# A change to a kernel

A Trainium2 kernel in raw Bass. Each change is traced through the code before it is run; then its result is given, and at the end why.

## The inputs

From the reference program:

~~~python
kernel_name = 'mk_adaln_d2_jaxref_r8_ab4df4'
~~~

The reference program's inputs, by name, type and shape:

~~~text
L0_attn_x: float32 [4, 1024, 128]
L0_attn_Wi: float32 [512, 128]
L0_attn_conv_w: float32 [256, 1, 4]
L0_attn_conv_b: float32 [256]
L0_attn_Wx: float32 [96, 256]
L0_attn_Wdt: float32 [256, 64]
L0_attn_bdt: float32 [256]
L0_attn_A_log: float32 [256, 16]
L0_attn_Dp: float32 [256]
L0_attn_Wo: float32 [128, 256]
L0_ffn_router_w: float32 [8, 128]
L0_ffn_w_gate: float32 [8, 256, 128]
L0_ffn_w_up: float32 [8, 256, 128]
L0_ffn_w_down: float32 [8, 128, 256]
L0_c: float32 [4, 128]
L0_wmod: float32 [128, 768]
L1_attn_W_in: float32 [128, 772]
L1_attn_conv_w: float32 [512, 4]
L1_attn_conv_b: float32 [512]
L1_attn_dt_bias: float32 [4]
L1_attn_A_log: float32 [4]
L1_attn_D: float32 [4]
L1_attn_rms_w: float32 [256]
L1_attn_W_out: float32 [256, 128]
L1_attn_ln_g: float32 [128]
L1_attn_ln_b: float32 [128]
L1_ffn_gate_w: float32 [8, 128]
L1_ffn_gate_b: float32 [8]
L1_ffn_expert_bias: float32 [8]
L1_ffn_w1: float32 [8, 128, 512]
L1_ffn_b1: float32 [8, 512]
L1_ffn_w2: float32 [8, 512, 128]
L1_ffn_b2: float32 [8, 128]
L1_c: float32 [4, 128]
L1_wmod: float32 [128, 768]
~~~

## The kernel

This version passes the check below. Parts that the changes do not touch are left out, as marked.

~~~python
from contextlib import ExitStack
import concourse.bass as bass
from concourse import mybir
ALU = mybir.AluOpType
ACT = mybir.ActivationFunctionType
F32 = mybir.dt.float32
BF16 = mybir.dt.bfloat16
F16 = mybir.dt.float16
AX = mybir.AxisListType.X
P = 128
NBATCH = 4
SEQ = 1024
# ... lines 13 to 15 left out
COL = 512
NCOL = SEQ // COL
TAPS = 4
PAD = TAPS - 1
# ... lines 20 to 22 left out
HALVES = D_IN // P
N0 = 16
RANK = 64
# ... lines 26 to 38 left out
               "fetched3 fetched4 fetched5 fetched6 fetched7 stored0 stored1")
ROUTE_SEMS = "step chosen_done counted marked taken split spot_step"
def mamba(nc, a, m):
    UNITS = 2 * N0
    TOTAL = NBATCH * UNITS
    BS, CS, BUS, HS, DS, XS = 4, 5, 5, 6, 5, 3
    LEAD = 3
    on_pool = lambda g: g % UNITS % 3 == 2
    vector_products = [0]
    pool_products = [0]
    for g in range(TOTAL):
        vector_products.append(vector_products[-1] + (0 if on_pool(g) else 2))
        pool_products.append(pool_products[-1] + (1 if on_pool(g) else 0))
    Z, XP = (5, 6, 8, 11), (4, 7, 10, 13)
    Z_SILU, X_SILU, LOW, V, SOFT, SUM, U = 12, 14, 16, 18, 23, 25, 27
    GATE, OUT, COUNT = (18, 1), (22, 2), (24, 5)
    MOMENTS, ROOT, SHIFT, HAT, TURN, BACK, LOGITS = 14, 15, 16, 25, (27, 29), (28, 30), 31
    CHAIN = 8
    halves = [(j, c) for c in range(NCOL) for j in range(HALVES)]
    half_of = lambda g: g % UNITS // N0
    kept_by_pool = lambda g: half_of(g) == 0 and on_pool(g)
    kept_by_act = lambda g: half_of(g) == 0 and not on_pool(g)
    act_kept, pool_kept = [0], [0]
# ... lines 62 to 68 stand in the diff
    ROWS, STORE_ROWS, LOAD_ROWS, WEIGH_OUT, FIRST_MOD, LAYER1 = 3, 11, 13, 17, 9, 4
    BLOCKS = 12
    CLEARED, FIRST_MOMENTS = 1, 2 + BT + 6
    SCALED = FIRST_MOMENTS + 2
    TAPPED = SCALED + TAPS
    DIAGONAL = TAPPED + HALVES
    OTHER_MOMENTS = DIAGONAL + TILES - BT + 6
    SHIFTED = OTHER_MOMENTS + 1
    MODULATED = SHIFTED + 7
    SILU_C, FIRST_ROOT, DECAY0, OTHER_ROOT, DECAY1 = 1, 3, 4, 6, 7
    def pieces(b, s):
        out = []
        if b == 0:
            if s == FIRST_MOD:
                out += [("columns", 0, 0)]
            if s == FIRST_LOW:
# ... lines 85 to 90 stand in the diff
        if s in Z:
            out += [("z", b, Z.index(s))]
        if b + 1 < NBATCH:
            if s in XP:
                out += [("x", b + 1, XP.index(s))]
            if LOW <= s < LOW + 2:
# ... lines 97 to 102 stand in the diff
            out += [("back", b - 1, BACK.index(s))]
        return out
    early_keys = [("turn", 0, 0), ("x", 0, 0), ("x", 0, 1), ("turn", 0, 1), ("low", 0, 0), ("v", 0, 0), ("v", 0, 1),
                  ("turn", 1, 0), ("turn", 1, 1), ("x", 0, 2), ("x", 0, 3), ("mod", 0, 0), ("mod", 0, 1), ("mod", 0, 2)]
    place, placed = {}, {}
    for key in early_keys:
        place[key] = len(place)
    for b in range(NBATCH):
        for s in range(UNITS):
            placed[b, s] = len(place)
            for key in pieces(b, s):
                place[key] = len(place)
    read = lambda *key: place[key] + 1
    with ExitStack() as ctx:
        sb = lambda name, shape, dt=F32: ctx.enter_context(nc.sbuf_tensor("ma_" + name, shape, dt))
        sem = lambda name: m.kept.enter_context(nc.semaphore("ma_" + name))
        y_ps = ctx.enter_context(nc.psum_tensor("y_ps", [P, HALVES, COL], F32))
        decay = [ctx.enter_context(nc.psum_tensor(f"decay_ps{i}", [P, COL], F32)) for i in range(DS)]
        piece = ctx.enter_context(nc.psum_tensor("piece_ps", [P, COL], F32))
        x_at = [sb(f"xp{i}", [P, HALVES, COL]) for i in range(XS)]
        xp = lambda b, c: x_at[(NCOL * b + c) % XS]
        sz = sb("sz", [P, HALVES, SEQ])
        delta = [sb(f"delta{r}", [P, HALVES, SEQ]) for r in range(2)]
        u = [sb(f"u{r}", [P, HALVES, SEQ]) for r in range(2)]
        low = sb("low", [RANK + 2 * N0, SEQ])
        row_b = [sb(f"row_b{i}", [P, COL]) for i in range(BS)]
        row_c = [sb(f"row_c{i}", [P, COL]) for i in range(CS)]
        bu = [sb(f"bu{i}", [P, HALVES, COL]) for i in range(BUS)]
        h = [sb(f"h{i}", [P, HALVES, COL]) for i in range(HS)]
        carry = sb("carry", [P, HALVES, N0])
        cT, scT = sb("cT", [P, 2, NBATCH]), sb("scT", [P, 2, NBATCH])
        dp0, rms = sb("dp0", [P, HALVES]), sb("rms", [P, HALVES])
        wo = sb("wo", [P, NBATCH, HALVES, P])
        hat = sb("hat", [P, BT, P])
        mean, var, shift = (sb(n, [P, BT]) for n in ("mean", "var", "shift"))
        rows = [nc.dram_tensor(f"bc_rows{b}", (2 * N0, SEQ), F32).ap() for b in range(NBATCH)]
        first_x, mod_loaded, taps_loaded, x_loaded, rest_loaded = (
# ... lines 140 to 150 stand in the diff
        loaded_b = [sem(f"loaded_b{i}") for i in range(BS)]
        loaded_c = [sem(f"loaded_c{i}") for i in range(CS)]
        block = ctx.enter_context(nc.Block())
        col = lambda c: slice(c * COL, (c + 1) * COL)
        both = lambda row: row[:].unsqueeze(1).broadcast_to([P, HALVES, COL])
        flat = lambda t: t[:].rearrange("p j t -> p (j t)")
        cw0, cw1 = (flat(delta[1])[:, i * TAPS * D_IN:(i + 1) * TAPS * D_IN].rearrange("p (k d) -> p k d", k=TAPS)
                    for i in range(2))
        wmod = [flat(u[1])[:, l * 6 * P:(l + 1) * 6 * P] for l in range(2)]
        win0, wout_raw = (flat(u[1])[:, 12 * P + i * D_IN:12 * P + (i + 1) * D_IN] for i in range(2))
        wout_raw = wout_raw.rearrange("p (j n) -> p j n", j=HALVES)
        modulation = m.gate[0:NBATCH].rearrange("b l g n d -> b (l g n) d")[:, 0:BLOCKS + 2, :]
        by_layer = modulation[:, 0:BLOCKS, :].rearrange("b (l j) d -> b l j d", l=2)
        ln_rows = m.lng_gate[0:NBATCH, 0:2, :]
        size = m.lnb_gate[0:NBATCH].rearrange("b (l g) d -> b l g d", l=2)
        xn = [h[0], h[HS - 1]]
        xn = [t[:].rearrange("p j (t d) -> p (j t) d", d=P) for t in xn]
        mean0, rstd0, tmp0, shift0 = m.weight[:, 0, :], m.weight[:, 1, :], m.mx[0][:, 0, :], m.mx[0][:, 1, :]
        first_banks = {("turn", 0, 0): (y_ps[:, 0, :], None), ("x", 0, 0): (decay[0][:], None),
                       ("x", 0, 1): (decay[1][:], None), ("turn", 0, 1): (decay[2][:], None),
                       ("low", 0, 0): (decay[3][:], None), ("v", 0, 0): (decay[4][:], None),
                       ("v", 0, 1): (piece[:], None), ("turn", 1, 0): (y_ps[:, 0, :], ("turn", 0, 0)),
                       ("turn", 1, 1): (y_ps[:, 1, :], None), ("x", 0, 2): (piece[:], ("v", 0, 1)),
                       ("x", 0, 3): (y_ps[:, 0, :], ("turn", 1, 0)), ("mod", 0, 0): (y_ps[:, 1, :], ("turn", 1, 1)),
                       ("mod", 0, 1): (piece[:], ("x", 0, 2)), ("mod", 0, 2): (y_ps[:, 0, :], ("x", 0, 3))}
        last_use = [("x", 0, 0), ("x", 0, 1), ("turn", 0, 1), ("low", 0, 0), ("v", 0, 0)]
        bank_of = lambda key: first_banks[key][0] if key in first_banks else piece[:]
        def delta_ready(engine, b, c):
# ... lines 179 to 185 stand in the diff
                sp.wait_ge(piece_read, read("low", b, NCOL - 1))
                sp.dma_start(rows[b], low[RANK:RANK + 2 * N0, :]).then_inc(stored, 16)
            def store_half(c):
                sp.wait_ge(piece_read, read("low", 0, c))
                sp.dma_start(rows[0][:, col(c)], low[RANK:RANK + 2 * N0, col(c)]).then_inc(stored, 16)
            def load_b(g):
                b, c, n = g // UNITS, half_of(g), g % N0
                if g < UNITS and n == 0:
                    sp.wait_ge(stored, 16 * (c + 1))
                elif g % UNITS == 0:
                    sp.wait_ge(stored, 16 * (b + 2))
                if g >= BS:
                    sp.wait_ge(bu_done, g - BS + 1)
                sp.dma_start(row_b[g % BS][:], rows[b][2 * n, col(c)].partition_broadcast(P)).then_inc(loaded_b[g % BS], 16)
            def load_c(g):
                b, c, n = g // UNITS, half_of(g), g % N0
                if g >= CS:
                    before = g - CS
                    sp.wait_ge(product_done, vector_products[before + 1])
                    if pool_products[before + 1]:
                        sp.wait_ge(pool_product_done, pool_products[before + 1])
                sp.dma_start(row_c[g % CS][:], rows[b][2 * n + 1, col(c)].partition_broadcast(P)
                             ).then_inc(loaded_c[g % CS], 16)
            def store_rows(b):
                sp.wait_ge(piece_read, read("back", b, 1))
# ... lines 211 to 228 left out
            load(m.ident[:], a["ident"], mod_loaded)
# ... lines 230 to 272 left out
            for g in range(TOTAL):
                b, s = g // UNITS, g % UNITS
                if g == FIRST_LOW + 4:
# ... lines 276 to 298 left out
        def _(pe):
            def project(bank, weights, b, c, taps):
                for k in taps:
                    mm = pe.matmul(bank, weights(k), m.hT[:, b, c * COL + k:c * COL + k + COL],
                                   start=(k == taps[0]), stop=(k == taps[-1]))
                return mm
            def wait_x(b, c):
                if b + c == 0:
                    pe.wait_ge(piece_read, read("x", 0, 1))
                else:
                    pe.wait_ge(silu_done, 2 * b + c)
            def columns(bank, l):
                for g in range(2):
                    for j in range(2):
                        mm = pe.matmul(bank[:, (2 * g + j) * NBATCH:(2 * g + j + 1) * NBATCH],
                                       wmod[l][:, (3 * g + j) * P:(3 * g + j + 1) * P], scT[:, l, :], start=True, stop=True)
                return mm
            def make(key, bank):
                kind, b, i = key
                if kind == "turn":
# ... lines 319 to 323 left out
                    for t in range(BT // 2):
                        mm = pe.transpose(bank[:, t * P:(t + 1) * P], source[:, i * (BT // 2) + t, :], m.ident[:])
                elif kind == "hat":
                    pe.wait_ge(hat_done, BT * (b + 2) + (i + 1) * (BT // 2))
                    for t in range(BT // 2):
                        mm = pe.transpose(bank[:, t * P:(t + 1) * P], hat[:, i * (BT // 2) + t, :], m.ident[:])
                elif kind == "back":
                    for t in range(i * (BT // 2), (i + 1) * (BT // 2)):
                        mm = pe.transpose(bank[:, t % (BT // 2) * P:(t % (BT // 2) + 1) * P],
                                          m.hT[:, b, PAD + t * P:PAD + (t + 1) * P], m.ident[:])
                elif kind == "x":
                    j, c = halves[i]
                    pe.wait_ge(piece_read, read("turn", b, c))
                    mm = project(bank, lambda k: m.wc0[:, k, j * P:(j + 1) * P], b, c, range(TAPS))
                elif kind == "z":
                    j, c = halves[i]
                    mm = project(bank, lambda k: m.wz0[:, j * P:(j + 1) * P], b, c, [PAD])
                elif kind == "low":
                    wait_x(b, i)
                    for j in range(HALVES):
                        mm = pe.matmul(bank[0:RANK + 2 * N0, :], m.wx[:, j, :], xp(b, i)[:, j, :], start=(j == 0),
                                       stop=(j == 1))
                elif kind == "v":
# ... lines 347 to 352 stand in the diff
                    for l in range(2):
                        mm = pe.matmul(bank[0:NBATCH, l * 2 * P:(l + 1) * 2 * P], scT[:, l, :], wmod[l][:, COL:6 * P],
                                       start=True, stop=True)
                else:
                    l = i // 2
                    mm = pe.matmul(bank[0:NBATCH, :], scT[:, l, :], wmod[l][:, 0:COL], start=True, stop=True)
                mm.then_inc(piece_done, 1)
            def skip(b, c):
                if b + c > 0:
                    pe.wait_ge(yg_done, 2 * b + c)
                else:
                    pe.wait_ge(piece_read, read("mod", 0, 2))
                    pe.wait_ge(prep, DIAGONAL)
                wait_x(b, c)
                for j in range(HALVES):
                    pe.matmul(y_ps[:, j, :], m.diagD0[:, j, :], xp(b, c)[:, j, :], start=True, stop=True)
            def add_state(g):
                if g % N0 == 0:
                    skip(g // UNITS, half_of(g))
                for j in range(HALVES):
                    if on_pool(g):
                        pe.wait_ge(pool_product_done, pool_products[g + 1])
                    else:
                        pe.wait_ge(product_done, vector_products[g] + j + 1)
                    mm = pe.matmul(y_ps[:, j, :], m.ident[:], h[g % HS][:, j, :], start=False, stop=True,
                                   skip_group_check=True)
                mm.then_inc(acc_done, 1)
            def project_out(b, c):
# ... lines 381 to 383 left out
                if c == 0:
                    pe.wait_ge(piece_read, placed[b, OUT[0]])
                elif b == 0:
                    pe.wait_ge(piece_read, placed[1, OUT[1]])
# ... lines 388 to 395 left out
            def logits(b):
                pe.wait_ge(piece_read, read("back", b, 1))
# ... lines 398 to 405 left out
            pe.wait_ge(mod_loaded, 48)
            columns(y_ps[:, 1, :], 0).then_inc(mod_done, 1)
            for key in early_keys:
                bank, before = first_banks[key]
                if before is not None:
                    pe.wait_ge(piece_read, read(*before))
                if key == ("x", 0, 0):
                    pe.wait_ge(prep, CLEARED)
                    pe.wait_ge(prep, TAPPED)
                if key == ("turn", 1, 1):
                    pe.wait_ge(prep, SCALED)
                if key == ("low", 0, 0):
                    pe.wait_ge(taps_loaded, 16 * 8)
                if key == ("mod", 0, 0):
                    pe.wait_ge(rest_loaded, 16 * 13)
                make(key, bank)
            for b in range(NBATCH):
                for s in range(UNITS):
                    if s == OUT[0]:
                        project_out(b, 0)
                    if b > 0 and s == OUT[1]:
                        project_out(b - 1, 1)
                    for key in pieces(b, s):
# ... lines 429 to 435 stand in the diff
                        logits(b - 1)
                    if b * UNITS + s >= 2:
                        add_state(b * UNITS + s - 2)
            add_state(TOTAL - 2)
            add_state(TOTAL - 1)
            project_out(NBATCH - 1, 1)
        @block.scalar
        def _(act):
            def soften(b, c):
                r = b % 2
                act.wait_ge(piece_read, read("v", b, 2 * c + 1))
                act.activation(u[r][:, :, col(c)], u[r][:, :, col(c)], ACT.Exp, scale=-1.0).then_inc(soft_step, 1)
            def soften_log(b, c):
                r = b % 2
                act.wait_ge(soft_step, 2 * b + c + 1)
                act.activation(u[r][:, :, col(c)], u[r][:, :, col(c)], ACT.Ln, bias=1.0).then_inc(ln_done, 1)
            def read_piece(key):
                kind, b, i = key
                bank = bank_of(key)
                act.wait_ge(piece_done, place[key] + 1)
                if kind in ("turn", "hat"):
                    sub = int(kind == "hat")
                    ins = act.activation(m.hT[:, b, PAD + i * COL:PAD + (i + 1) * COL], bank, ACT.Identity,
                                         bias=m.shift[:, 0, sub, b:b + 1], scale=m.scale[:, 0, sub, b:b + 1])
                elif kind == "back":
                    ins = act.activation(hat[:, i * (BT // 2):(i + 1) * (BT // 2), :],
                                         bank.rearrange("p (t d) -> p t d", t=BT // 2), ACT.Copy)
                elif kind == "x":
                    j, c = halves[i]
                    if 2 * b + c >= XS:
                        act.wait_ge(u_done, 2 * b + c - XS + 1)
                    ins = act.activation(xp(b, c)[:, j, :], bank, ACT.Identity if b + c > 0 else ACT.Silu,
                                         bias=m.cb0[:, j:j + 1])
                elif kind == "z":
                    j, c = halves[i]
                    ins = act.activation(sz[:, j, col(c)], bank, ACT.Copy)
                elif kind == "low":
                    if b > 0:
                        act.wait_ge(stored, 16 * (b + 1))
                    ins = act.activation(low[:, col(i)], bank[0:RANK + 2 * N0, :], ACT.Copy)
                elif kind == "v":
                    j, c = halves[i]
                    r = b % 2
                    if b == 1:
                        act.wait_ge(pool_prep, 10)
                    if b > 1:
# ... lines 482 to 487 stand in the diff
                    ins = act.activation(m.scale[:, 1], columns[:, :, 1, :], ACT.Identity, bias=1.0)
                elif i == 1:
                    two = bank[0:NBATCH, :].rearrange("b (l n d) -> b l n d", l=2, n=2)
                    act.activation(modulation[:, 4:6, :], two[:, 0], ACT.Copy)
                    ins = act.activation(modulation[:, 10:12, :], two[:, 1], ACT.Copy)
                else:
                    l = i // 2
                    ins = act.activation(modulation[:, 6 * l:6 * l + 4, :],
                                         bank[0:NBATCH, :].rearrange("b (n d) -> b n d", n=4), ACT.Copy)
                ins.then_inc(piece_read, 1)
            def state_decay(g, j):
                b, c, n = g // UNITS, half_of(g), g % N0
                s = 2 * g + j
                if n == 0 and j == 0:
                    delta_ready(act, b, c)
                if s == 0:
                    act.wait_ge(pool_prep, 1)
                if s < DS:
                    act.wait_ge(piece_read, read(*last_use[s]))
                else:
                    before, side = (s - DS) // 2, (s - DS) % 2
                    if on_pool(before):
# ... lines 510 to 512 left out
                    if kept_by_act(before):
                        act.activation(carry[:, side, before % N0:before % N0 + 1], decay[s % DS][:, COL - 1:COL], ACT.Copy
                                       ).then_inc(act_carry, 1)
                        act.wait_ge(act_carry, act_kept[before] + side + 1)
                act.activation(decay[s % DS][:], delta[b % 2][:, j, col(c)], ACT.Exp, scale=m.negA0[:, j, n:n + 1]
# ... lines 518 to 523 left out
            def make_hat(b, t):
                if t == 0:
# ... lines 526 to 528 left out
                    else:
                        act.wait_ge(piece_done, read("turn", 3, 1))
                act.activation(hat[:, t, :], m.X[:, b * BT + t, :], ACT.Identity, bias=shift[:, t:t + 1],
                               scale=var[:, t:t + 1]).then_inc(hat_done, 1)
            def make_first_hat(b, t):
                if t == 0:
                    act.wait_ge(prep, SHIFTED)
                    if b == 3:
                        act.wait_ge(piece_done, read("turn", 2, 1))
# ... lines 538 to 572 left out
            act.wait_ge(piece_read, read("x", 0, 3))
            xs = xp(0, 1)
            act.activation(xs[:], xs[:], ACT.Silu).then_inc(silu_done, 1)
            act.preload_act_table_set("natural_log_exp_and_others")
            for b in range(NBATCH):
                more = b + 1 < NBATCH
                for s in range(UNITS):
# ... lines 580 to 596 left out
                    if more and s == X_SILU:
                        act.wait_ge(piece_read, read("x", b + 1, 3))
                        for c in range(NCOL):
                            xs = xp(b + 1, c)
                            act.activation(xs[:], xs[:], ACT.Silu).then_inc(silu_done, 1)
                        act.preload_act_table_set("natural_log_exp_and_others")
                    if s == Z_SILU:
                        act.wait_ge(piece_read, read("z", b, 3))
                        for c in range(NCOL):
                            z = sz[:, :, col(c)]
                            act.activation(z, z, ACT.Silu).then_inc(z_silu_done, 1)
                        act.preload_act_table_set("natural_log_exp_and_others")
                    if b == 0 and s == ROWS:
                        act.wait_ge(rest_loaded, 16 * 13)
                        act.activation(m.negA1[:], m.negA1[:], ACT.Exp).then_inc(act_prep, 1)
                    if b == 0 and s == FIRST_SOFT:
                        soften(0, 1)
                    if b == 0 and s == FIRST_SOFT + 1:
                        soften_log(0, 1)
                    if more and s == SOFT:
                        for c in range(NCOL):
                            soften(b + 1, c)
                    if more and SOFT < s <= SOFT + 2:
# ... lines 620 to 629 stand in the diff
                pool.tensor_tensor(u[r][:, :, col(c)], delta[r][:, :, col(c)], xp(b, c)[:], ALU.mult).then_inc(u_done, 1)
            def make_bu(g):
                b, c = g // UNITS, half_of(g)
                pool.wait_ge(loaded_b[g % BS], 16 * (g // BS + 1))
                pool.wait_ge(u_done, 2 * b + c + 1)
                if g >= BUS:
                    pool.wait_ge(scan_done, 2 * (g - BUS) + 2)
                pool.tensor_tensor(bu[g % BUS][:], u[b % 2][:, :, col(c)], both(row_b[g % BS]), ALU.mult).then_inc(bu_done, 1)
            def times_c(g):
                n = g % N0
                pool.wait_ge(loaded_c[g % CS], 16 * (g // CS + 1))
                pool.wait_ge(scan_done, 2 * g + 2)
                hs = h[g % HS]
                if kept_by_pool(g):
                    pool.tensor_copy(carry[:, :, n:n + 1], hs[:, :, COL - 1:COL]).then_inc(pool_carry, 1)
                    pool.wait_ge(pool_carry, pool_kept[g + 1])
                pool.tensor_tensor(hs[:], hs[:], both(row_c[g % CS]), ALU.mult).then_inc(pool_product_done, 1)
            def moments(b):
                tiles = slice(b * BT, (b + 1) * BT)
                even, odd = m.stats[:, tiles, 1], m.stats[:, tiles, 4]
                pool.wait_ge(counted, BT * (b + 1))
                if b > 0:
                    pool.wait_ge(hat_done, BT * (b + 2))
# ... lines 653 to 665 left out
                pool.wait_ge(rstd_done, b + 1)
                pool.tensor_tensor(shift[:], mean[:], var[:], ALU.mult).then_inc(shift_done, 1)
            def prepare_layer1(i):
                if i == 0:
                    pool.wait_ge(rest_loaded, 16 * 13)
                if i < TAPS:
                    pool.tensor_tensor(m.wc1[:, i, :], m.win1[:, 0:D_IN], cw1[:, i, :], ALU.mult).then_inc(pool_prep, 1)
                elif i < TAPS + HALVES:
                    j = i - TAPS
                    pool.tensor_scalar(m.wout1[:, j, :], wout_raw[:, j, :], rms[:, j:j + 1], None, ALU.mult
                                       ).then_inc(pool_prep, 1)
                else:
                    pool.tensor_scalar(m.count128[:], m.count[:, 0:TILES], float(P), None, ALU.mult).then_inc(pool_prep, 1)
                    pool.tensor_tensor(m.gb1[:, 0, :], m.gb1[:, 0, :], m.gb1[:, 1, :], ALU.add).then_inc(pool_prep, 1)
                    pool.wait_ge(act_prep, DECAY1)
                    pool.tensor_scalar(m.negA1[:], m.negA1[:], -1.0, None, ALU.mult).then_inc(pool_prep, 1)
            def weigh_out(b):
                pool.wait_ge(rows_moved, 16 * 2)
                pool.tensor_tensor(wo[:, b], m.wo0[:], m.gate[:, 0, 0, b, :].unsqueeze(1).broadcast_to([P, HALVES, P]),
                                  ALU.mult).then_inc(wo_done, 1)
            pool.wait_ge(act_prep, DECAY0)
            pool.tensor_scalar(m.negA0[:], m.negA0[:], -1.0, None, ALU.mult).then_inc(pool_prep, 1)
            for g in range(LEAD):
# ... lines 689 to 702 stand in the diff
                    weigh_out(s - WEIGH_OUT)
                if g + LEAD < TOTAL:
                    make_bu(g + LEAD)
                if g > 0 and on_pool(g - 1):
                    times_c(g - 1)
                if b > 0:
                    if s == MOMENTS:
                        moments(b - 1)
                    if s == SHIFT:
                        make_shift(b - 1)
            if on_pool(TOTAL - 1):
                times_c(TOTAL - 1)
        @block.vector
        def _(dve):
            def scan(g, j):
                n = g % N0
                s = 2 * g + j
                dve.wait_ge(bu_done, g + 1)
                dve.wait_ge(decay_done, s + 1)
                d = decay[s % DS]
                if on_pool(g) and g >= HS:
                    dve.wait_ge(acc_done, g - HS + 1)
                past = 0.0
# ... lines 726 to 734 left out
            def times_c(g, j):
# ... lines 736 to 739 left out
                elif g in (0, HS - 1):
                    dve.wait_ge(piece_done, read("turn", min(g, 1), 1))
                dve.wait_ge(loaded_c[g % CS], 16 * (g // CS + 1))
                dve.tensor_tensor(h[g % HS][:, j, :], decay[s % DS][:], row_c[g % CS][:], ALU.mult).then_inc(product_done, 1)
            def gate(b, c):
                dve.wait_ge(acc_done, b * UNITS + (c + 1) * N0)
                dve.wait_ge(z_silu_done, 2 * b + c + 1)
                z = sz[:, :, col(c)]
                dve.tensor_tensor(z, y_ps[:], z, ALU.mult).then_inc(yg_done, 1)
            def make_first_delta():
                d = delta[0][:, :, col(0)]
                dve.wait_ge(ln_done, 1)
                dve.tensor_tensor(d, d, u[0][:, :, col(0)], ALU.add).then_inc(first_delta, 1)
# ... lines 753 to 763 left out
            def then_prep(ins):
                preps[0] += 1
                ins.then_inc(prep, 1)
# ... lines 767 to 786 left out
            def modulate_rows(i):
                gates = by_layer[:, :, 2:6:3, :]
                settle()
                if i == 0:
                    dve.wait_ge(piece_read, read("mod", 0, 2))
                    scales = by_layer[:, :, 1:6:3, :]
                    then_prep(dve.tensor_scalar(scales, scales, 1.0, None, ALU.add))
                elif i == 1:
                    then_prep(dve.tensor_scalar(size, gates, -1.0, 0.25, ALU.mult, ALU.max))
                elif i == 2:
                    then_prep(dve.scalar_tensor_tensor(size, gates, 1.0, size, ALU.mult, ALU.max))
                elif i == 3:
                    then_prep(dve.tensor_scalar(gates, gates, 0.0, 2.0, ALU.is_ge, ALU.mult))
                elif i == 4:
# ... lines 801 to 823 left out
            for j in range(HALVES):
                then_prep(dve.tensor_scalar(m.diagD0[:, j, :], m.ident[:], dp0[:, j:j + 1], None, ALU.mult))
# ... lines 826 to 832 left out
            dve.wait_ge(first_delta, 1)
            dve.tensor_tensor(u[0][:, :, col(0)], delta[0][:, :, col(0)], xp(0, 0)[:], ALU.mult).then_inc(u_done, 1)
# ... lines 835 to 863 left out
def route(nc, a, m, layer):
# ... lines 865 to 872 left out
    own_marks = lambda g: sum(2 if q in by_act else 3 for q in range(g))
    with ExitStack() as ctx:
        sb = lambda name, shape, dt=F32: ctx.enter_context(nc.sbuf_tensor(tag + name, shape, dt))
        sem = lambda name: m.kept.enter_context(nc.semaphore(tag + name))
# ... lines 877 to 902 left out
        if layer == 0:
# ... lines 904 to 908 left out
            moment_step, root_step, hat_done, act_hat_done, turned, written, lg_done, back_done, back_read = (
                sem(n) for n in "moment_step root_step hat_done act_hat_done turned written lg_done back_done "
# ... lines 911 to 913 left out
        def _(pe):
            if layer == 0:
                for r in range(2):
                    pe.wait_ge(hat_done if r else act_hat_done, HALF)
                    for t in range(HALF):
                        tr = pe.transpose(hat_ps[r][:, t * P:(t + 1) * P], hat[:, r * HALF + t, :], m.ident[:])
# ... lines 920 to 926 left out
                for r in range(2):
                    for t in range(r * HALF, (r + 1) * HALF):
                        tr = pe.transpose(hat_ps[r][:, t % HALF * P:(t % HALF + 1) * P],
                                          m.hT[:, LAST, PAD + t * P:PAD + (t + 1) * P], m.ident[:])
# ... lines 931 to 946 left out
        def _(act):
            if layer == 0:
# ... lines 949 to 960 left out
                for r in range(2):
                    act.wait_ge(back_done, r + 1)
                    act.activation(hat[:, r * HALF:(r + 1) * HALF, :], hat_ps[r][:].rearrange("p (t d) -> p t d", t=HALF),
                                   ACT.Copy).then_inc(back_read, 1)
# ... lines 965 to 974 left out
        def _(dve):
            steps = m.route_steps
            def step_of(ins):
                steps[0] += 1
                ins.then_inc(step, 1)
            def settle():
                dve.wait_ge(step, steps[0])
            def then(ins):
                step_of(ins)
# ... lines 984 to 1088 left out
def sorted_experts(nc, m, layer):
# ... lines 1090 to 1093 left out
    GROUP, READ = 4, 8
    ROWS, AHEAD, WS, HS = 8, 4, 7, 3
    tag = f"s{layer}_"
    with ExitStack() as ctx:
        sb = lambda name, shape, dt=F32: ctx.enter_context(nc.sbuf_tensor(tag + name, shape, dt))
        sem = lambda name: m.sems["so_" + name]
# ... lines 1100 to 1108 left out
        copied, turned, turn_read, up_done, act_done, ht_done, out_done, out_read = (
            sem(n) for n in "copied turned turn_read up_done act_done ht_done out_done out_read".split())
        fetched = [sem(f"fetched{i}") for i in range(ROWS)]
        stored = [sem(f"stored{i}") for i in range(2)]
# ... lines 1113 to 1122 left out
        def _(pe):
            def turn(s):
# ... lines 1125 to 1127 left out
                pe.transpose(xt_ps[s % 2][:, 0:P], rows[s % ROWS][:], m.ident[:]).then_inc(turned, 1)
# ... lines 1129 to 1153 left out
        def _(act):
            def read_turned(s):
# ... lines 1156 to 1158 left out
                act.activation(xt[s % 2][:], xt_ps[s % 2][:, 0:P], ACT.Copy).then_inc(turn_read, 1)
            def activate(s):
# ... lines 1161 to 1165 left out
                else:
                    if s >= HS:
                        act.wait_ge(out_done, base + s - HS + 1)
                    for f in range(FB):
                        ins = act.activation(ht[s % HS][:, f * P:(f + 1) * P], up_ps[s % 2][:, f * P:(f + 1) * P],
                                             ACT.Relu, bias=w[s % WS][:, 2 * F1 + f:2 * F1 + f + 1])
                    ins.then_inc(ht_done, 1)
# ... lines 1173 to 1178 left out
        def _(dve):
# ... lines 1180 to 1194 left out
            def read_out(s):
                g, t = s // GROUP, s % GROUP
                if t == 0 and g >= 2:
                    dve.wait_ge(stored[g % 2], 16 * (base // (2 * GROUP) + g // 2))
# ... lines 1199 to 1216 left out
        def _(sp):
            for g in range(slots // GROUP):
                sp.wait_ge(out_read, base + (g + 1) * GROUP)
                sp.dma_start(m.ys[layer][g * GROUP * P:(g + 1) * GROUP * P, :].rearrange("(q p) d -> p q d", p=P),
                             outs[g % 2][:]).then_inc(stored[g % 2], 16)
            for r in range(2):
                sp.wait_ge(stored[r], 16 * ((base + slots) // (2 * GROUP)))
def combine(nc, m):
    GROUP = 4
    GROUPS = TILES // GROUP
    BUFFERS = 4
    with ExitStack() as ctx:
        sb = lambda name, shape, dt=F32: ctx.enter_context(nc.sbuf_tensor("c1_" + name, shape, dt))
        sem = lambda name: m.kept.enter_context(nc.semaphore("c1_" + name))
        y = [sb(f"y{i}", [P, GROUP, P]) for i in range(BUFFERS)]
        fetched, before = m.rows_fetched, m.fetches
        x_done, stored = sem("x_done"), sem("stored")
# ... lines 1234 to 1253 left out
        def _(sp):
            for g in range(GROUPS):
                sp.wait_ge(x_done, 2 * g + 2)
                sp.dma_start(m.out[g // 2, g % 2 * COL:(g % 2 + 1) * COL, :].rearrange("(t p) d -> p t d", p=P),
                             m.X[:, g * GROUP:(g + 1) * GROUP, :]).then_inc(stored, 16)
            sp.wait_ge(stored, 16 * GROUPS)
def middle(nc, m):
    ROUNDS = range(NBATCH + 2)
    UPDATES = BT - 1
    GROUP, GROUPS, FETCH = 4, 2, 4
# ... lines 1264 to 1267 left out
    CS, AHEAD = 3, 4
    valid = lambda b: 0 <= b < NBATCH
    def pieces(b, s):
# ... lines 1271 to 1287 left out
        elif valid(n):
            if s < 4:
                out += [("x", n, s // 2, s % 2)]
            elif s < 6:
# ... lines 1292 to 1297 left out
    halves = [[("raw", 0, 2, c), ("raw", 0, 3, c), ("x", 0, 0, c), ("x", 0, 1, c)] for c in range(NCOL)]
# ... lines 1299 to 1301 left out
    for key in [("n10", 0, 0)] + halves[0] + [("n10", 0, 1)] + halves[1] + gates + rows_back:
# ... lines 1303 to 1307 left out
    read = lambda *key: place[key] + 1
# ... lines 1309 to 1313 left out
    with ExitStack() as ctx:
        sb = lambda name, shape, dt=F32: ctx.enter_context(nc.sbuf_tensor("mi_" + name, shape, dt))
        two = lambda name, shape: [sb(f"{name}{i}", shape) for i in range(2)]
        sem = lambda name: m.kept.enter_context(nc.semaphore("mi_" + name))
# ... lines 1318 to 1332 left out
        xdt, xdd, S = (two(n, [P, HEADS, HD]) for n in ("xdt", "xdd", "S"))
# ... lines 1334 to 1339 left out
        rows = [nc.dram_tensor(f"cs_rows{b}", (BT * HEADS, P), F32).ap() for b in range(NBATCH)]
# ... lines 1341 to 1348 left out
        names = ("piece_done piece_read silu_done conv_step combined small hats_done n10_var n10_rstd n10_xn "
# ... lines 1350 to 1354 left out
        (piece_done, piece_read, silu_done, conv_step, combined, small, hats_done, n10_var, n10_rstd, n10_xn,
# ... lines 1356 to 1359 left out
         x_done, below_done, ex_done) = (sem(n) for n in names)
        cs_loaded = [sem(f"cs_loaded{i}") for i in range(CS)]
        fetched = [sem(f"fetched{i}") for i in range(FETCH)]
        m.rows_fetched, m.fetches = fetched, 16 * 2 * GROUP * (TILES // GROUP // FETCH)
        block = ctx.enter_context(nc.Block())
        col = lambda c: slice(c * COL, (c + 1) * COL)
# ... lines 1366 to 1371 left out
        def wait(engine, semaphore, count):
            if count > 0:
                engine.wait_ge(semaphore, count)
        @block.sync
        def _(sp):
# ... lines 1377 to 1391 left out
            def store_normed(n):
                sp.wait_ge(piece_read, read("back11", n, 1))
# ... lines 1394 to 1410 left out
        def _(pool):
# ... lines 1412 to 1432 left out
            for n in range(3):
                for g in range(GROUPS):
                    if (n, g) == (1, 0):
                        pool.wait_ge(n10_xn, GROUP)
                    elif (n, g) == (1, 1):
                        pool.wait_ge(n10_xn, BT)
                    elif (n, g) == (2, 0):
                        pool.wait_ge(piece_read, read("raw", 0, 3, 1))
                    elif (n, g) == (2, 1):
# ... lines 1442 to 1460 left out
        def _(pe):
            def piece(key):
                i = place[key]
                bank = pre[i % 2]
                wait(pe, piece_read, i - 1)
                kind, n = key[:2]
                if kind in ("n10", "n11"):
                    r = key[2]
                    pe.wait_ge(n10_xn if kind == "n10" else n11_xn, BT * n + (r + 1) * GROUP)
                    for t in range(GROUP):
                        mm = pe.transpose(bank[:, t * P:(t + 1) * P], m.rows[:, n * BT + r * GROUP + t, :], m.ident[:])
                elif kind in ("back10", "back11"):
                    r = key[2]
                    pe.wait_ge(piece_read, read("n10" if kind == "back10" else "n11", n, r))
                    for t in range(r * GROUP, (r + 1) * GROUP):
                        mm = pe.transpose(bank[:, t % GROUP * P:(t % GROUP + 1) * P], m.hT[:, n, PAD + t * P:PAD + (t + 1) * P],
                                          m.ident[:])
                else:
                    j, c = key[2:]
                    pe.wait_ge(piece_read, read("n10", n, c))
                    taps = range(TAPS) if kind == "x" else [PAD]
                    for k in taps:
                        weights = (m.wc1[:, k, j * P:(j + 1) * P] if kind == "x" else
                                   m.win1[:, j * P:(j + 1) * P] if kind == "raw" else m.wz1[:, j * P:(j + 1) * P])
                        mm = pe.matmul(bank[:], weights, m.hT[:, n, c * COL + k:c * COL + k + COL],
                                       start=(k == taps[0]), stop=(k == taps[-1]))
                mm.then_inc(piece_done, 1)
            def time_steps(n):
                pe.wait_ge(piece_read, read("n10", n, 1))
# ... lines 1490 to 1500 left out
            def logits(n):
                pe.wait_ge(piece_read, read("n11", n, 1))
# ... lines 1503 to 1506 left out
            def overlap(T):
                b = T // BT
                pe.wait_ge(silu_done, SILU * b + 2)
                pe.matmul(g_ps, xbc[b % 2][2][:, tok(T)], xbc[b % 2][3][:, tok(T)], start=True, stop=True
                          ).then_inc(g_done, 1)
            def turn(T):
                b, t = divmod(T, BT)
                pe.wait_ge(silu_done, SILU * b + 4)
# ... lines 1515 to 1517 left out
                for j in range(3 if t < UPDATES else 2):
                    tr = pe.transpose(tr_ps[:, j * P:(j + 1) * P], xbc[b % 2][j][:, tok(T)], m.ident[:])
# ... lines 1520 to 1567 left out
            for key in halves[0]:
# ... lines 1569 to 1571 left out
            for key in halves[1][:3]:
# ... lines 1573 to 1575 left out
            for key in halves[1][3:] + gates:
# ... lines 1577 to 1607 left out
        def _(act):
            def read_piece(key):
                i = place[key]
                bank = pre[i % 2]
                kind, n = key[:2]
                act.wait_ge(piece_done, i + 1)
                if kind in ("n10", "n11"):
                    sub, r = int(kind == "n11"), key[2]
                    ins = act.activation(m.hT[:, n, PAD + r * COL:PAD + (r + 1) * COL], bank[:], ACT.Identity,
                                         bias=m.shift[:, 1, sub, n:n + 1], scale=m.scale[:, 1, sub, n:n + 1])
                elif kind in ("back10", "back11"):
                    first = n * BT + key[2] * GROUP
                    ins = act.activation(m.rows[:, first:first + GROUP, :], bank[:].rearrange("p (t d) -> p t d", t=GROUP),
                                         ACT.Copy)
                else:
                    j, c = key[2:]
                    if kind == "raw":
                        wait(act, conv_step, convolved(n))
                    dst = (raw[j - 2][:, PAD + c * COL:PAD + (c + 1) * COL] if kind == "raw" else
                           xbc[n % 2][j][:, col(c)] if kind == "x" else sz[n % 2][:, j, col(c)])
                    ins = act.activation(dst, bank[:], ACT.Copy)
                ins.then_inc(piece_read, 1)
# ... lines 1630 to 1643 left out
            def exps(n):
                act.wait_ge(sums_done, n + 1)
                wait(act, row_stored, 16 * n)
                act.activation(row_sb[:], row_ps, ACT.Copy).then_inc(row_read, 1)
# ... lines 1648 to 1650 left out
            def enter(n):
                act.wait_ge(piece_read, read("x", n, 1, 1))
                act.wait_ge(conv_step, convolved(n) + 2 * TAPS)
                for j in (2, 3, 0, 1):
                    xs = xbc[n % 2][j]
                    act.activation(xs[:], xs[:], ACT.Silu, bias=m.cb1[:, j:j + 1]).then_inc(silu_done, 1)
            def gate(n):
                act.wait_ge(piece_read, read("z", n, 1, 1))
                for j in range(HALVES):
                    z = sz[n % 2][:, j, :]
                    act.activation(z, z, ACT.Silu).then_inc(silu_done, 1)
# ... lines 1662 to 1666 left out
            def spans(T):
# ... lines 1668 to 1671 left out
                for h in range(HEADS):
                    ins = act.activation(dec[T % AHEAD][:, h, :], cs[T % CS][:, h, :], ACT.Relu, scale=-1.0,
                                         bias=cum[b % 2][:, t, h:h + 1])
                ins.then_inc(rel_done, 1)
# ... lines 1676 to 1687 left out
            def apply(n):
                act.wait_ge(ln_shift, n + 1)
                o = outs[n % 2]
                for t in range(BT):
                    ins = act.activation(o[:, t, :], o[:, t, :], ACT.Identity, bias=shifted[:, t:t + 1],
                                         scale=rstd["ln"][:, t:t + 1])
                ins.then_inc(ln_applied, 1)
# ... lines 1695 to 1703 left out
            for key in halves[0]:
# ... lines 1705 to 1707 left out
            for key in halves[1][:2]:
                read_piece(key)
            soften(0)
            read_piece(halves[1][2])
            exps(0)
            for c in range(NCOL):
                if c == 1:
                    read_piece(halves[1][3])
                    for key in gates:
                        read_piece(key)
                act.wait_ge(piece_read, read("x", 0, 1, c))
                act.wait_ge(conv_step, (c + 1) * 2 * TAPS)
                for j in (2, 3, 0, 1):
                    xs = xbc[0][j][:, col(c)]
                    silu = act.activation(xs, xs, ACT.Silu, bias=m.cb1[:, j:j + 1])
                    if c == 1:
                        silu.then_inc(silu_done, 1)
# ... lines 1725 to 1762 left out
        def _(dve):
            steps = [0]
            def step(ins):
                steps[0] += 1
                ins.then_inc(small, 1)
# ... lines 1768 to 1807 left out
            def convolve(n, k):
                for q, j in enumerate(CONV):
                    src, dst, tap = raw[q][:, k:k + SEQ], xbc[n % 2][j], m.tap1[:, j, k:k + 1]
                    if k == 0:
                        dve.wait_ge(piece_read, read("raw", n, j, 1))
# ... lines 1813 to 1816 left out
            def convolve_half(c, k):
                for q, j in enumerate(CONV):
                    src, dst = raw[q][:, c * COL + k:c * COL + k + COL], xbc[0][j][:, col(c)]
                    tap = m.tap1[:, j, k:k + 1]
                    if k == 0:
                        dve.wait_ge(piece_read, read("raw", 0, j, c))
# ... lines 1823 to 1864 left out
            def new_state(T):
# ... lines 1866 to 1872 left out
                else:
                    dve.wait_ge(s_done, updates(T))
                    for h in range(HEADS):
                        ins = dve.scalar_tensor_tensor(new[:, h, :], old[:, h, :], elast[b % 2][:, t, h:h + 1],
                                                       added_ps[:, h, :], ALU.mult, ALU.add)
                    ins.then_inc(s_done, 1)
            def gate(T):
# ... lines 1880 to 1885 left out
                dve.wait_ge(silu_done, SILU * b + 6)
# ... lines 1887 to 1894 left out
            def scale_out(G):
# ... lines 1896 to 1898 left out
                dve.wait_ge(piece_read, read("back10", b, 1))
# ... lines 1900 to 2019 left out
def build(nc, a, out):
    with ExitStack() as ctx:
# ... lines 2022 to 2026 left out
        m.ident = sb("ident", [P, P])
# ... lines 2028 to 2083 left out
        for name in SORTED_SEMS.split():
            m.sems["so_" + name] = ctx.enter_context(nc.semaphore("so_" + name))
        for name in ROUTE_SEMS.split():
            m.sems["ro_" + name] = ctx.enter_context(nc.semaphore("ro_" + name))
# ... lines 2088 to 2102 left out
def kernel(**inputs):
# ... lines 2104 to 2140 left out
    arrays["ident"] = np.eye(P, dtype=np.float32)
# ... lines 2142 to 2149 left out
    for name, v in arrays.items():
        aps[name] = nc.dram_tensor("in_" + name, v.shape, mybir.dt.from_np(v.dtype), kind="ExternalInput").ap()
    out = nc.dram_tensor("out", (NBATCH, SEQ, P), F32, kind="ExternalOutput").ap()
# ... lines 2153 to 2155 left out
~~~

## The check

Each version is built for the chip and then run in the instruction-level simulator with its race detector on. The run must end, and the outputs must be finite and agree with the reference within bounds. A version can fail by a data race, a semaphore race, a deadlock, NaN or inf, wrong values, a read of memory that it has not written, or a refusal by the build. The simulator fills memory that was never written with NaN and refuses most reads of bytes that still belong to an earlier tile.

## Change 1, to the kernel above

~~~diff
--- before.py
+++ after.py
@@ -62,7 +62,7 @@
     for g in range(TOTAL):
         act_kept.append(act_kept[-1] + (2 if kept_by_act(g) else 0))
         pool_kept.append(pool_kept[-1] + (1 if kept_by_pool(g) else 0))
-    FIRST_LOW, FIRST_V, FIRST_SOFT, FIRST_SUM, FIRST_U = 1, 2, 5, 7, 8
+    FIRST_LOW, FIRST_V, FIRST_SOFT, FIRST_SUM, FIRST_U = 1, 2, 5, 7, 9
     WARM = 14
     FIRST_HAT = {2: 9, 3: 17}
     FIRST_TURN = {2: 14, 3: 24}
@@ -85,6 +85,8 @@
                 out += [("low", 0, 1)]
             if FIRST_V <= s < FIRST_V + HALVES:
                 out += [("v", 0, HALVES + s - FIRST_V)]
+            if s == FIRST_SUM:
+                out += [("sum", 0, HALVES), ("sum", 0, HALVES + 1)]
             for n in FIRST_TURN:
                 if FIRST_TURN[n] <= s < FIRST_TURN[n] + 2:
                     out += [("turn", n, s - FIRST_TURN[n])]
@@ -97,6 +99,8 @@
                 out += [("low", b + 1, s - LOW)]
             if V <= s < V + 4:
                 out += [("v", b + 1, s - V)]
+            if SUM <= s < SUM + 2:
+                out += [("sum", b + 1, 2 * (s - SUM)), ("sum", b + 1, 2 * (s - SUM) + 1)]
         if b > 0 and s in TURN:
             out += [("hat", b - 1, TURN.index(s))]
         if b > 0 and s in BACK:
@@ -140,11 +144,11 @@
             sem(n) for n in "first_x mod_loaded taps_loaded x_loaded rest_loaded".split())
         mod_done, prep, act_prep, pool_prep, xn_done, rows_moved = (
             sem(n) for n in "mod_done prep act_prep pool_prep xn_done rows_moved".split())
-        (piece_done, piece_read, silu_done, z_silu_done, soft_step, ln_done, first_delta, delta_done, u_done, stored, bu_done,
+        (piece_done, piece_read, silu_done, z_silu_done, soft_step, ln_done, first_delta, u_done, stored, bu_done,
          decay_done, scan_done, product_done, pool_product_done, acc_done, yg_done, out_done, x_done, wo_done,
          counted, chain, var_log, rstd_done, shift_done, hat_done, logits_done, logits_read, act_carry,
          pool_carry) = (
-            sem(n) for n in ("piece_done piece_read silu_done z_silu_done soft_step ln_done first_delta delta_done u_done stored "
+            sem(n) for n in ("piece_done piece_read silu_done z_silu_done soft_step ln_done first_delta u_done stored "
                              "bu_done decay_done scan_done product_done pool_product_done acc_done yg_done out_done "
                              "x_done wo_done counted chain var_log rstd_done shift_done hat_done logits_done "
                              "logits_read act_carry pool_carry").split())
@@ -179,7 +183,7 @@
             if b + c == 0:
                 engine.wait_ge(first_delta, 1)
             else:
-                engine.wait_ge(delta_done, 2 * b + c)
+                engine.wait_ge(piece_read, read("sum", b, 2 * c + 1))
         @block.sync
         def _(sp):
             def store(b):
@@ -347,6 +351,11 @@
                     j, c = halves[i]
                     pe.wait_ge(piece_read, read("low", b, c))
                     mm = pe.matmul(bank, m.wdt0[:, j * P:(j + 1) * P], low[0:RANK, col(c)], start=True, stop=True)
+                elif kind == "sum":
+                    j, c = halves[i]
+                    pe.wait_ge(ln_done, 2 * b + c + 1)
+                    pe.matmul(bank, m.ident[:], delta[b % 2][:, j, col(c)], start=True, stop=False)
+                    mm = pe.matmul(bank, m.ident[:], u[b % 2][:, j, col(c)], start=False, stop=True)
                 elif kind == "columns":
                     mm = columns(bank, 1)
                 elif i == 1:
@@ -429,7 +438,7 @@
                         pe.wait_ge(piece_read, place[key])
                         if b > 0 and s == (XP[0] if b + 1 < NBATCH else Z[0]):
                             pe.wait_ge(x_done, 2 * (b - 1) + 2)
-                        if s in (FIRST_TURN[3], TURN[0]):
+                        if s in (FIRST_TURN[3], SUM, TURN[0]):
                             pe.wait_ge(x_done, 2 * b + 1)
                         make(key, piece[:])
                     if b > 0 and s == LOGITS:
@@ -482,6 +491,9 @@
                         act.wait_ge(bu_done, (b - 1) * UNITS)
                     act.activation(delta[r][:, j, col(c)], bank, ACT.Relu, bias=m.bdt0[:, j:j + 1])
                     ins = act.activation(u[r][:, j, col(c)], bank, ACT.Abs, bias=m.bdt0[:, j:j + 1])
+                elif kind == "sum":
+                    j, c = halves[i]
+                    ins = act.activation(delta[b % 2][:, j, col(c)], bank, ACT.Copy)
                 elif kind == "columns":
                     columns = bank[:, 0:4 * NBATCH].rearrange("p (g j b) -> p g j b", g=2, j=2)
                     act.activation(m.shift[:, 1], columns[:, :, 0, :], ACT.Copy)
@@ -620,10 +632,6 @@
                         soften_log(b + 1, s - SOFT - 1)
         @block.gpsimd
         def _(pool):
-            def make_delta(b, c):
-                d = delta[b % 2][:, :, col(c)]
-                pool.wait_ge(ln_done, 2 * b + c + 1)
-                pool.tensor_tensor(d, d, u[b % 2][:, :, col(c)], ALU.add).then_inc(delta_done, 1)
             def make_u(b, c):
                 r = b % 2
                 delta_ready(pool, b, c)
@@ -689,14 +697,10 @@
                 make_bu(g)
             for g in range(TOTAL):
                 b, s = g // UNITS, g % UNITS
-                if g == FIRST_SUM:
-                    make_delta(0, 1)
                 if g == FIRST_U:
                     make_u(0, 1)
                 if b == 0 and LAYER1 <= s < LAYER1 + TAPS + HALVES + 1:
                     prepare_layer1(s - LAYER1)
-                if b + 1 < NBATCH and SUM <= s < SUM + 2:
-                    make_delta(b + 1, s - SUM)
                 if b + 1 < NBATCH and U <= s < U + 2:
                     make_u(b + 1, s - U)
                 if b == 0 and WEIGH_OUT <= s < WEIGH_OUT + NBATCH:
~~~

### Trace

1. The diff, hunk by hunk.
- FIRST_U goes from 8 to 9.
- pieces() for b == 0 gets ("sum", 0, 2) and ("sum", 0, 3) at s = 7.
- pieces() for b + 1 < 4 gets sums 0, 1 of b+1 at s = 25 and sums 2, 3 at s = 26.
- Semaphore delta_done leaves both the name tuple and the string.
- delta_ready waits piece_read at read("sum", b, 2c+1) instead of delta_done.
- make() gets "sum": two matmuls by m.ident into `bank`, from delta and u.
- The x_done wait before a piece now covers s == SUM.
- read_piece gets "sum": Copy of the bank into delta[b % 2][:, j, col(c)].
- Pool loses make_delta and its two call sites.

2. Names and keys. `halves` is (0,0), (1,0), (0,1), (1,1). For b = 0, indices 2 and 3 are j = 0, 1 of c = 1; c = 0 keeps first_delta. For b ≥ 1, indices 0 to 3 are all placed, so read("sum", b, 1) and read("sum", b, 3) exist. In make() and read_piece the "sum" branch stands before `elif i == 1`, so index 1 or 3 does not fall into the mod code. `bank_of` gives piece[:] for keys outside first_banks. The 30 names match in tuple and string with delta_done gone from both. No printed line still uses delta_done.

3. Operands. PE reads SBUF fp32 [128,128] and [128,512] and writes one 2 KiB bank: 512 fp32, legal. The first matmul has start=True and the second start=False, adjacent in PE program order, with no other start in that bank between them. The second therefore adds: delta + u. Identity times finite values gives finite values; relu and log(1+exp(-|x|)) are finite. The same fp32 identity product already carries the states in add_state. ACT reads PSUM and writes fp32 SBUF with Copy, which sits in every table set by the Trainium skill's page on ScalarE, so the Exp/Ln set survives.

4. Are both inputs complete when PE reads them? u is finished by soften_log, `then_inc(ln_done, 1)`, the (2b+c+1)th increment; PE waits `ln_done, 2 * b + c + 1`. For (0,1) that is 2, for (1,0) 3, for (3,1) 8. delta's Relu carries no increment, but it precedes the Abs that raises piece_read, and soften waits for read("v", b, 2c+1). The skill page on TensorE calls the ACT queue strict FIFO; the Abs, Exp and Ln follow it there. The removed Pool addition had exactly this wait as its protection, so the source has moved to PE with the same count.

5. Can the PE read of delta or u collide with a later write? ACT's Copy into delta follows `act.wait_ge(piece_done, place[key] + 1)`, raised by the second matmul. PE MATMULs complete in program order, so both reads are over. make_u overwrites u[r] on all j after delta_ready, piece_read at index 2c+1, which comes after both j of that c. This covers u as well as delta.

6. Later readers of delta. Pool's make_u and ACT's state_decay both go through delta_ready. ACT waits for its own read increment, so the Copy is complete before Exp. For g = 16 the sum was read around slot 7; for g = 32 around slot 25. delta[r] is refilled for b > 1 after `bu_done, (b - 1) * UNITS`, which lies past make_u of b-2 on Pool. u[1] and delta[1] hold scratch weights at first; the v pieces of b = 1, guarded by pool_prep 10, replace them at slots 18 to 21, before the sum at 25.

7. Piece bank against project_out. project_out(b, 0) at s = 22 waits piece_read placed[b, 22], and its result is consumed under x_done; its bank is in omitted lines, but the waits suggest `piece`. Which piece comes next? For b = 0 it is turn 3 at s = 24, which waits x_done ≥ 1; then s = 25 waits 1 again. For b = 1, 2 the next used to be TURN[0] = 27 and is now SUM = 25, and the new tuple member waits x_done ≥ 2b+1 there, 3 and 5. For b = 3 no sum exists and 27 keeps its wait. Does project_out(b, 1) need a new guard? For b = 0 it waits placed[1, 2], computed after the sums at 25 and 26. For b ≥ 1, "back" at slot 30 is later than the sums and logits(b-1) waits for it at slot 31. The sums at s = 7 have no project_out outstanding. All covered.

8. Deadlock, first trip. ACT issues Exp(0,1) at slot 5 and Ln at slot 6; PE makes sum (0,2) at slot 7, waits for its read before (0,3), then x(1,1). ACT's read loop is omitted; if it reads in place order, as the numbering requires, and no earlier than slot 7, the log comes first. Does ACT reach slot 7 while PE stands before add_state(5)? acc_done is 5 then. decay 7 needs banks freed by unit 4 or 5, and scan and product of unit 5 need no acc_done since g < HS = 6. Pool at g = 9 has made bu through 11 and times_c(5), so its new wait in make_u(0,1) starves nobody. u_done = 2 is first needed by make_bu(16) at g = 13.

9. Deadlock, middle trip, b = 0, 1 or 2. Log of c = 0 is at slot 24 and of c = 1 at 25; sums are at 25 and 26, one slot behind each. PE blocked at slot 26 has done add_state through 23, giving acc_done 24 within the batch. The scan of Pool unit 26 needs only 21. Pool reaches make_u at 27 and 28 with bu made to 29 and 30, and times_c(23) issued at 24, so add_state(23) can proceed. ACT at slot 26 needs decay banks of units about 24, whose scan and products lie behind. x_done at slot 25 for b > 0 depends on out_done from slot 22 and on DVE. DVE's slot is omitted, but the batch 0 wait at 24 is even earlier. No printed cycle. The last batch, b = 3, adds no sum.

10. Semaphore order. piece_read and piece_done each have one incrementing engine and grow in one sequence built from the same pieces(). ln_done is incremented only by ACT. No value can be met by a foreign increment.

11. Removed waits. make_delta took away Pool's ln_done wait. Pool's make_u still gets it transitively: piece_read from piece_done from PE's ln_done. Moving FIRST_U to 9 leaves prepare_layer1 independent of u[0].

12. Weighing. No fault was met. The riskiest new access is the sum matmul into `piece` at slot 25 for b = 1, 2, closed by `if s in (FIRST_TURN[3], SUM, TURN[0])`. What remains is the omitted ACT read loop and the DVE slots. The version is expected to pass.

Verdict before the run: it passes the check (chance of passing: 90 in 100).

### Result

The version passed the check. It also gave the right result on a Trainium2 chip.

## Why change 1 passed

A near version failed with a data race:

~~~text
PsumBankConflict: PSUM bank conflict (core 0): PE WRITE(piece_ps) and the earlier DVE READ(piece_ps) both use PSUM bank 7, partitions 0-31, and nothing orders them: the earlier instruction is DVE instruction #282 and engine PE is only synchronized with DVE instructions through #280.
Prior Instruction I-4487 : DVE TensorTensor wait:S[ma_out_done]>=3 out=[dt.float32@X_set+1024:[[4096, 128], [1, 512]]] in=[dt.float32@X_set+1024:[[4096, 128], [1, 512]], dt.float32@piece_ps_set:[[512, 128], [1, 512]]] op=AluOpType.add  update:S[ma_x_done]++1
[cut]
~~~

From that version to this one:

~~~diff
--- before.py
+++ after.py
@@ -439,5 +439,5 @@
                         if b > 0 and s == (XP[0] if b + 1 < NBATCH else Z[0]):
                             pe.wait_ge(x_done, 2 * (b - 1) + 2)
-                        if s in (FIRST_TURN[3], TURN[0]):
+                        if s in (FIRST_TURN[3], SUM, TURN[0]):
                             pe.wait_ge(x_done, 2 * b + 1)
                         make(key, piece[:])
~~~

For b = 1 and 2 the change puts a piece between `project_out(b, 0)` at s = 22 and the "hat" piece at 27: the sums at s = 25. The next PE write to `piece` therefore comes two slots earlier. PE's loop wait on `piece_read` covers only ACT's reads. DVE reads the projection out of the same bank and reports that through `x_done`. `if s in (FIRST_TURN[3], SUM, TURN[0])` adds `pe.wait_ge(x_done, 2 * b + 1)` at 25, which is 3 for b = 1 and 5 for b = 2.

The near version lacked `SUM` there. Its message names a PE write to `piece_ps` against I-4487, a DVE add that waits `ma_out_done` >= 3 and raises `ma_x_done`. The third projection is that of (1, 0), so the unguarded write is likely the first sum matmul of b = 1, s = 25. For b = 0 the wait at 24 (`FIRST_TURN[3]`) already covered the bank.

The inputs hold too: `pe.wait_ge(ln_done, 2 * b + c + 1)` follows the log of u, and `delta_ready` holds Pool and ACT until both halves j are read back.

The rule comes from the message and from the Trainium skill's page on PSUM: two engines on one bank and quadrant must be ordered. The near version on a chip is not run; that page lists PE writes with VectorE reads as `PSUM_COLLISION`.

The trace in hindsight. Step 7 decided it: it found the piece that follows each `project_out(b, 0)` and closed the gap at 25 with `x_done` values 3 and 5. Its "the waits suggest `piece`" was a guess over left-out lines; the near message, with DVE reading `piece_ps`, confirms it.

Step 2 is false in "The 30 names match": the changed tuple and string each hold 29 names, and they match.

Steps 8 and 9 rested on ACT's omitted read loop and DVE's omitted slots. The pass shows that no deadlock arises in this build.

To carry over. When a change adds pieces to a shared PSUM bank, find for each the last reader of that bank on every engine; a wait on one reader's semaphore (`piece_read`) does not cover another reader (`x_done`) unless the first is itself ordered after it.
